# A change to a kernel

A Trainium2 kernel in raw Bass. Each change is traced through the code before it is run; then its result is given, and at the end why.

## The inputs

From the reference program:

~~~python
kernel_name = 'mk_adaln_ffn_d1_seqx_r2_9d275b'
~~~

The reference program's inputs, by name, type and shape:

~~~text
x: float32 [16, 512, 512]
fside_16xSxS_0: float32 [16, 512, 512]
cond_64: float32 [16, 64]
mask_BxS_bk0: bool [16, 512]
L0_cond_g_in: float32 [512]
L0_cond_null_attn_bias: float32 [16]
L0_cond_Wq: float32 [512, 1024]
L0_cond_Wkv: float32 [512, 128]
L0_cond_Wo: float32 [1024, 512]
L0_cond_g_out: float32 [512]
L0_ffn_norm_weight: float32 [512]
L0_ffn_router_weight: float32 [16, 512]
L0_ffn_router_bias: float32 [16]
L0_ffn_fc1_weight: float32 [16, 2048, 512]
L0_ffn_fc1_bias: float32 [16, 2048]
L0_ffn_fc2_weight: float32 [16, 512, 2048]
L0_ffn_fc2_bias: float32 [16, 512]
~~~

## The kernel

This version passes the check below. Parts that the changes do not touch are left out, as marked.

~~~python
from contextlib import ExitStack
import concourse.bass as bass
import concourse.mybir as mybir
from concourse.alu_op_type import AluOpType as ALU
F32 = mybir.dt.float32
F32R = mybir.dt.float32r
BF16 = mybir.dt.bfloat16
I32 = mybir.dt.int32
U32 = mybir.dt.uint32
U8 = mybir.dt.uint8
I16 = mybir.dt.int16
U16 = mybir.dt.uint16
ACT = mybir.ActivationFunctionType
AX_X = mybir.AxisListType.X
P = 128
B, S, D = 16, 512, 512
# ... lines 17 to 23 left out
CAP = N // E
# ... lines 25 to 70 left out
def make_lists(nc, ctx, io, keep):
    with ExitStack() as scope:
# ... lines 73 to 90 left out
        with nc.Block() as block:
            @block.sync
            def _(sp):
# ... lines 94 to 102 left out
            def _(pool):
# ... lines 104 to 126 left out
            def _(act):
# ... lines 128 to 142 left out
            def _(dve):
# ... lines 144 to 201 left out
def attend(nc, ctx, io, keep):
    with ExitStack() as scope:
# ... lines 204 to 243 left out
        bank = [scope.enter_context(nc.psum_tensor(f"attend_bank{n}", [P, 512], F32)) for n in range(8)]
# ... lines 245 to 320 left out
        with nc.Block() as block:
            @block.sync
            def _(sp):
# ... lines 324 to 414 left out
            def _(pool):
# ... lines 416 to 550 left out
            def _(act):
# ... lines 552 to 695 left out
            def _(dve):
# ... lines 697 to 923 left out
            def _(pe):
# ... lines 925 to 998 left out
                def keep_going(times, out):
                    for _ in range(times):
                        nc.tensor.transpose(out[:, 0:P], ident[:, :], ident[:, :])
                keep_going(55, bank[1])
                def turn(j, on, upto, edge):
# ... lines 1004 to 1035 left out
                    if on(0):
# ... lines 1037 to 1042 left out
                        if edge and j == 0:
                            keep_going(8, bank[1])
# ... lines 1045 to 1050 left out
                    if is_last(edge, on, -5):
                        keep_going(13, bank[0])
# ... lines 1053 to 1057 left out
                    if is_last(edge, on, -6):
                        keep_going(27, bank[0])
# ... lines 1060 to 1089 left out
                    if on(-6):
# ... lines 1091 to 1094 left out
                        if is_last(edge, on, -6):
                            keep_going(18, bank[0])
# ... lines 1097 to 1150 left out
        with nc.Block() as block:
            @block.sync
            def _(sp):
# ... lines 1154 to 1156 left out
            def _(pool):
# ... lines 1158 to 1160 left out
            def _(act):
# ... lines 1162 to 1164 left out
            def _(dve):
# ... lines 1166 to 1168 left out
            def _(pe):
                for s in cleared[4::5]:
                    pe.sem_clear(s)
def route_and_experts(nc, ctx, io, keep):
    HALF = CAP // 2
# ... lines 1174 to 1189 left out
    with ExitStack() as scope:
# ... lines 1191 to 1200 left out
        w1_lo = sb("w1_lo", [P, 2, 7, 2 * P], F32R)
# ... lines 1202 to 1207 left out
        p1_copy = sb("p1_copy", [P, HALF])
        p5_copy = sb("p5_copy", [P, HALF])
        u2_copy = sb("u2_copy", [P, HALF])
        x_hi = sb("x_hi", [P, 2, 7, 2, HALF], F32R)
        x_lo = sb("x_lo", [P, 2, 7, 2, HALF], F32R)
        x_raw = sb("x_raw", [P, 4, 2, HALF])
# ... lines 1214 to 1245 left out
        b_turn = bank("b_turn")
# ... lines 1247 to 1272 left out
        same_i, same, before = p1_copy[:, 0:P].bitcast(I32), p1_copy[:, P:2 * P], p5_copy[:, 0:P]
# ... lines 1274 to 1278 left out
        b_b11, b_b21, b_b12, b_b22 = b_y[0], b_y[1], b_b, b_turn
# ... lines 1280 to 1295 left out
        first_raw_ready, first_hi, first_lo, weight_step = sem("first_raw_ready"), sem("first_hi"), sem("first_lo"), sem("weight_step")
# ... lines 1297 to 1322 left out
        x_turned, x_raw_ready, t_ready = sem("x_turned"), sem("x_raw_ready"), sem("t_ready")
# ... lines 1324 to 1327 left out
        with nc.Block(no_gpsimd_drain=True) as block:
            @block.sync
            def _(sp):
# ... lines 1331 to 1378 left out
            def _(pool):
                def weight_sums(turn, g, slot):
                    pool.wait_ge(w1_in[slot], (turn + 1) * 16)
                    if not (isinstance(g, int) and g < 2):
                        pool.wait_ge(w1_lo_done, (g - 1) * 2)
                    alone(pool, passed)
                    a21, a11, a12, a22 = [w1_raw[:, slot, n, :] for n in range(4)]
                    s1, s2, s3, s4 = [s_raw[:, slot, n, :] for n in range(4)]
                    nc.gpsimd.tensor_tensor(s1, a21, a22, ALU.add).then_inc(s_done, 1)
                    nc.gpsimd.tensor_tensor(s3, a11, a21, ALU.subtract).then_inc(s_done, 1)
                    pool.wait_ge(s_done, g * 4 + 1)
                    nc.gpsimd.tensor_tensor(s2, s1, a11, ALU.subtract).then_inc(s_done, 1)
                    pool.wait_ge(s_done, g * 4 + 3)
                    nc.gpsimd.tensor_tensor(s4, a12, s2, ALU.subtract).then_inc(s_done, 1)
                def move_list(n):
                    pool.wait_ge(meta_in, n * CT * 16)
                    alone(pool, passed)
                    pool.wait_ge(list_ready, 2 * n)
                    alone(pool, passed)
                    pool.dma_start(ahead[:, :, :].rearrange("p f c -> p (f c)"),
                                   list_i[:, :, :, :].rearrange("a q f c -> a (q f c)").bitcast(U32)).then_inc(list_moved, 16)
                def fetch_meta(n):
                    if isinstance(n, int) and n == 0:
                        pool.wait_ge(meta_out, 16 * L)
                        pool.wait_ge(first_ids_ready, 2)
                    else:
                        pool.wait_ge(list_moved, n * 16)
                        alone(pool, passed)
                        pool.wait_ge(next_ready, 2 * n)
                    alone(pool, passed)
                    for c in range(CT):
                        pool.indirect_dma_start(rows_meta[:, c, :], None, keep["meta_dram"],
                                                bass.IndirectOffsetOnAxis(ahead[:, TOKEN, c:c + 1], 0)).then_inc(meta_in, 16)
                def fetch_rows(n):
                    first = isinstance(n, int) and n == 0
                    if first:
                        pool.wait_ge(first_ids_ready, 1)
                    else:
                        pool.wait_ge(list_moved, n * 16)
                        alone(pool, passed)
                        pool.wait_ge(x_turned, n * KD)
                    alone(pool, passed)
                    for c in range(CT):
                        pool.indirect_dma_start(rows[:, c, :], None, keep["xn_dram"],
                                                bass.IndirectOffsetOnAxis(ahead[:, SOURCE, c:c + 1], 0))\
                            .then_inc(first_rows[c] if first else rows_in, 16)
                def keep_ids(n):
                    nc.gpsimd.tensor_copy(next_ids[:, :], ahead[:, TOKEN, :]).then_inc(next_ready, 1)
                def adopt(n):
                    pool.wait_ge(next_ready, 2 * (n + 1))
                    alone(pool, passed)
                    nc.gpsimd.tensor_copy(ids[:, :], next_ids[:, :]).then_inc(ids_ready, 1)
                    nc.gpsimd.tensor_copy(weight[:, :], next_weight[:, :]).then_inc(weight_ready, 1)
                    pool.wait_ge(weight_ready, n + 1)
                    pool.wait_ge(ids_ready, n + 1)
                    alone(pool, passed)
                def add_rows(n):
                    for c in range(CT):
                        pool.wait_ge(y_scaled, n * CT + c + 1)
                        alone(pool, passed)
                        pool.indirect_dma_start(io["out"], bass.IndirectOffsetOnAxis(ids[:, c:c + 1], 0), y[:, c, :],
                                                None, compute_op=ALU.add).then_inc(y_added, 16)
                pool.iota(same_i, [[1, P]], base=P, channel_multiplier=-1).then_inc(same_int, 1)
                pool.memset(zero, 0.0).then_inc(iota_ready, 1)
                pool.memset(share[:, :], -(CAP + 1.0) / L).then_inc(iota_ready, 1)
                pool.iota(tile_id[:, :], [[1, J], [J, L]], base=0, channel_multiplier=0,
                          allow_small_or_imprecise_dtypes=True).then_inc(iota_ready, 1)
                pool.iota(part_id[:, :], [[1, 1]], base=0, channel_multiplier=1,
                          allow_small_or_imprecise_dtypes=True).then_inc(iota_ready, 1)
                pool.iota(ids_a[:, :], [[1, LA]], base=0, channel_multiplier=0,
                          allow_small_or_imprecise_dtypes=True).then_inc(iota_ready, 1)
                pool.iota(ids_b[:, :], [[2, LB]], base=1 - LB, channel_multiplier=0,
                          allow_small_or_imprecise_dtypes=True).then_inc(iota_ready, 1)
                pool.memset(pos_a[:, E:EP, :], -1.0).then_inc(iota_ready, 1)
                pool.memset(pos_b[:, E:EP, :], 0.0).then_inc(iota_ready, 1)
                pool.wait_ge(same_ready, 1)
                pool.affine_select(out=before, in_=same, compare_op=ALU.is_gt, fill=0.0, base=0,
                                   pattern=[[1, P]], channel_multiplier=-1).then_inc(before_ready, 1)
                pool.memset(spread_to[:, :, :], 1.0).then_inc(spread_ready, 1)
                pool.wait_ge(spread_ready, 1)
                pool.affine_select(out=spread_to[:, :, :], in_=spread_to[:, :, :], compare_op=ALU.is_equal, fill=0.0, base=0,
                                   pattern=[[-1, LB // CT], [1, P]], channel_multiplier=-(LB // CT)).then_inc(spread_ready, 1)
                pool.wait_ge(key_ready, 2)
# ... lines 1462 to 1468 stand in the diff
                weight_sums(1, 3, 1)
                pool.wait_ge(x_copied, 16)
                weight_sums(2, 4, 0)
                move_list(1)
                def of_expert(e):
                    first = isinstance(e, int)
                    fetch_rows(e + 1)
                    if first:
                        weight_sums(2, 5, 1)
                        fetch_meta(1)
                        adopt(0)
                    keep_ids(e + 1)
                    for q in range(4 if first else 3, Q + 2):
                        weight_sums(e * (Q // 2) + (q + 2) // 2, e * Q + (q + 2), q % 2)
                        if q == 7:
                            move_list(e + 2)
                        elif q == 8:
                            fetch_meta(e + 2)
                    add_rows(e)
                    weight_sums(e * (Q // 2) + (Q + 4) // 2, e * Q + (Q + 4), 0)
                    pool.wait_ge(y_added, (e + 1) * CT * 16)
                    adopt(e + 1)
                of_expert(0)
                with pool.Fori(1, E - 1) as e:
                    of_expert(e)
                for q in range(3, Q - 2):
                    weight_sums((E - 1) * (Q // 2) + (q + 2) // 2, (E - 1) * Q + q + 2, q % 2)
                add_rows(E - 1)
                pool.wait_ge(y_added, E * CT * 16)
                pool.wait_ge(meta_in, (E + 1) * CT * 16)
            @block.scalar
            def _(act):
                def split_w1_raw(turn, slot):
                    act.wait_ge(w1_in[slot], (turn + 1) * 16)
                    nc.scalar.activation(w1_hi[:, slot, 0:3, :], w1_raw[:, slot, 1:4, :], ACT.Copy).then_inc(w1_hi_done, 1)
                def split_w1_sums(g, slot):
                    act.wait_ge(s_done, (g + 1) * 4)
                    nc.scalar.activation(w1_hi[:, slot, 3:7, :], s_raw[:, slot, :, :], ACT.Copy)\
                        .then_inc(w1_hi_done, 1)
                def x_copy(n, k, source):
                    first = RAW_B12 if k < 2 else RAW_B22
                    act.wait_ge(x_turned, n * KD + k + 1)
                    nc.scalar.activation(x_raw[:, first:first + 2, k % 2, :],
                                         source[:, :].rearrange("p (b t) -> p b t", t=HALF), ACT.Copy)\
                        .then_inc(x_raw_ready, 1)
                def split_x_raw(n, side):
                    act.wait_ge(x_raw_ready, n * KD)
                    alone(act, passed)
                    nc.scalar.activation(side_of(x_hi, side, slice(B11, T1)),
                                         x_raw[:, RAW_B11:, :, :].rearrange("p b k t -> p (b k t)"), ACT.Copy)\
                        .then_inc(x_hi_ready, 1)
                def split_x_sums(n, side):
                    act.wait_ge(t_ready, (n + 1) * 8)
                    alone(act, passed)
                    nc.scalar.activation(side_of(x_hi, side, slice(T1, T4 + 1)),
                                         y[:, :, :].rearrange("p b n -> p (b n)"), ACT.Copy).then_inc(x_hi_ready, 1)
                def scale_row(n, c):
                    act.wait_ge(weight_ready, n + 1)
                    act.wait_ge(y_based, CT + n * CT + c + 1)
                    nc.scalar.activation(y[:, c, :], y[:, c, :], ACT.Copy, scale=weight[:, c:c + 1]).then_inc(y_scaled, 1)
                def last_bias(c):
                    act.wait_ge(weight_ready, E)
                    act.wait_ge(b2_in, E * 16)
                    nc.scalar.activation(y[:, c, :], b2[:, :], ACT.Copy, scale=weight[:, c:c + 1]).then_inc(bias_weighed, 1)
                def adopt_b1(e):
                    nc.scalar.activation(b1_now[:, :], b1[:, bass.ds(e, 1), :].rearrange("p o f -> p (o f)"), ACT.Copy)\
                        .then_inc(b1_ready, 1)
                def first_split(out, source):
                    nc.scalar.activation(side_of(x_hi, 0, slice(out, out + 1)), source, ACT.Copy).then_inc(first_hi, 1)
                def first_sum_split(out, ready):
                    act.wait_ge(t_ready, ready)
                    first_split(out, y[:, out - T1, :])
                def first_raw(out, source):
                    nc.scalar.activation(x_raw[:, out, :, :].rearrange("p k t -> p (k t)"), source, ACT.Copy)\
                        .then_inc(first_raw_ready, 1)
                def period(e, q, g, turn, ahead=True, begin=(), middle=(), end=()):
                    slot = q % 2
                    act.wait_ge(product_done, g * 7 + 1)
                    nc.scalar.activation(p1_copy[:, :], b_a[:, 0:HALF], ACT.Copy).then_inc(copy_done, 1)
                    for extra in begin:
                        extra()
                    act.wait_ge(product_done, 3 if isinstance(g, int) and g == 0 else g * 7 + 2)
                    nc.scalar.activation(p5_copy[:, :], b_b[:, 0:HALF], ACT.Copy).then_inc(copy_done, 1)
# ... lines 1552 to 1555 left out
                    nc.scalar.activation(u2_copy[:, :], b_a[:, 0:HALF], ACT.Copy).then_inc(copy_done, 1)
# ... lines 1557 to 1570 left out
                    nc.scalar.activation(h[:, 1, HALF:CAP], h[:, 1, HALF:CAP], ACT.Gelu,
                                         bias=b1_now[:, 2 * q + 1:2 * q + 2]).then_inc(gelu_done, 1)
                    act.wait_ge(product_done, g * 7 + 7)
                    nc.scalar.activation(h[:, 1, 0:HALF], b_a[:, 0:HALF], ACT.Gelu,
# ... lines 1575 to 1622 left out
                with act.Fori(0, E - 1) as e:
                    side = act.snap((e + 1) % 2)
                    for q in range(1, Q):
                        middle, end = (), ()
                        if q == 4:
                            middle = (lambda: x_copy(e + 1, 0, b_c),)
                            end = (lambda: x_copy(e + 1, 1, b_turn),)
                        elif q == 5:
                            middle = (lambda: x_copy(e + 1, 2, b_c),)
                            end = (lambda: x_copy(e + 1, 3, b_turn),)
# ... lines 1633 to 1645 left out
            def _(dve):
                def split_w1(g, slot, part):
                    dve.wait_ge(w1_hi_done, g * 2 + part + 1)
                    of, source = ((slice(0, 3), w1_raw[:, slot, 1:4, :]), (slice(3, 7), s_raw[:, slot, :, :]))[part]
                    nc.vector.tensor_tensor(w1_lo[:, slot, of, :], source, f32(w1_hi[:, slot, of, :]), ALU.subtract)\
                        .then_inc(w1_lo_done, 1)
                def digit(of, n, tiles, times):
                    return of[:, bass.ds(n, 1), tiles].rearrange("p o t -> p t o")\
                        .to_broadcast([P, tiles.stop - tiles.start, times])
# ... lines 1655 to 1699 left out
                def name_first():
                    dve.wait_ge(list_summed, 1)
                    nc.vector.tensor_copy(first_x[:, :, :].rearrange("a f b -> a (f b)"), b_turn[0:LA, 0:2 * LB]).then_inc(first_read, 1)
# ... lines 1703 to 1711 left out
                def name(n):
                    dve.wait_ge(list_summed, n + 1)
                    nc.vector.tensor_copy(name_odd[:, :], b_turn[LA:2 * LA, 2 * LB:4 * LB]).then_inc(name_ready, 1)
                    dve.wait_ge(name_ready, 3 * n - 2)
                    nc.vector.tensor_tensor(name_f[:, :], b_turn[0:LA, 0:2 * LB], name_odd[:, :], ALU.add).then_inc(name_ready, 1)
# ... lines 1717 to 1734 left out
                def x_sum(out, k, left, right):
                    nc.vector.tensor_tensor(y[:, out - T1, k * HALF:(k + 1) * HALF], left, right, ALU.subtract)\
                        .then_inc(t_ready, 1)
                def sum_at(n, k):
                    return y[:, n - T1, k * HALF:(k + 1) * HALF]
                def first_sum(out, left, right):
                    nc.vector.tensor_tensor(y[:, out - T1, :], left, right, ALU.subtract).then_inc(t_ready, 2)
                def first_low(out, source, ready):
                    dve.wait_ge(first_hi, ready)
                    nc.vector.tensor_tensor(side_of(x_lo, 0, slice(out, out + 1)), source,
                                            f32(side_of(x_hi, 0, slice(out, out + 1))), ALU.subtract).then_inc(first_lo, 1)
                def x_first(n, k, source):
                    dve.wait_ge(x_raw_ready, (n - 1) * KD + k + 1)
                    x_sum(T1, k, source[:, 0:HALF], x_raw[:, RAW_B11, k, :])
                def x_others(n, k, source):
                    dve.wait_ge(x_raw_ready, (n - 1) * KD + k + 3)
                    x_sum(T3, k, source[:, 0:HALF], x_raw[:, RAW_B12, k, :])
                    dve.wait_ge(t_ready, n * 8 + k + 1)
                    x_sum(T2, k, source[:, 0:HALF], sum_at(T1, k))
                    dve.wait_ge(t_ready, n * 8 + 4 + 3 * k)
                    x_sum(T4, k, source[:, HALF:CAP], sum_at(T2, k))
# ... lines 1756 to 1772 left out
                def period(q, g, ahead=True, middle=(), end=()):
# ... lines 1774 to 1779 left out
                    nc.vector.tensor_tensor(h[:, 0, 0:HALF], p1_copy[:, :], b_c[:, 0:HALF], ALU.add)\
# ... lines 1781 to 1786 left out
                    nc.vector.tensor_tensor(h[:, 0, HALF:CAP], u2_copy[:, :], b_b[:, 0:HALF], ALU.add)\
                        .then_inc(sum_done, 1)
                    dve.wait_ge(product_done, g * 7 + 6)
                    nc.vector.tensor_tensor(h[:, 1, HALF:CAP], p5_copy[:, :], b_a[:, 0:HALF], ALU.add)\
# ... lines 1791 to 1950 left out
                dve.wait_ge(first_raw_ready, 1)
                first_low(B11, raw_b11, 1)
                first_low(B21, b_b21[:, :], 2)
                dve.wait_ge(first_raw_ready, 2)
                first_sum(T1, raw_b12, raw_b11)
                dve.wait_ge(first_raw_ready, 3)
                dve.wait_ge(t_ready, 2)
# ... lines 1958 to 1960 left out
                dve.wait_ge(t_ready, 4)
# ... lines 1962 to 1969 left out
                def of_expert(e, side):
                    first = isinstance(e, int)
                    for q in range(1, Q):
# ... lines 1973 to 1987 left out
                        elif q == 4:
                            middle = (lambda: x_first(e + 1, 0, b_c),)
                            end = (lambda: x_first(e + 1, 1, b_turn),)
                            if first:
                                end += (lambda: hot(e + 2, 2), lambda: hot(e + 2, 3))
                        elif q == 5:
                            middle = (lambda: x_others(e + 1, 0, b_c),)
                            end = (lambda: x_others(e + 1, 1, b_turn),)
# ... lines 1996 to 2013 left out
            def _(pe):
                def make_list(n):
                    first = isinstance(n, int) and n == 0
                    if not first:
                        pe.wait_ge(hot_ready, 4 + n)
                        for t in range(0, NT, 2):
                            last = nc.tensor.matmul(b_turn[0:2 * LA, 0:4 * LB], hot_a[:, t:t + 2, :].rearrange("p t a -> p (t a)"),
                                                    named[:, t:t + 2, :, :].rearrange("p t f b -> p (t f b)"),
                                                    start=(t == 0), stop=(t == NT - 2))
                    for t in range(NT if first else 0):
                        if first and t % (NT // 2) == 0:
                            half = t // (NT // 2) + 1
                            if half == 2:
                                keep_going(6, b_c)
                            pe.wait_ge(hot_ready, 2 * half)
                            pe.wait_ge(first_part, half)
                        last = nc.tensor.matmul(b_turn[0:LA, 0:2 * LB], hot_a[:, t, :],
# ... lines 2031 to 2037 left out
                        last = nc.tensor.transpose(target[:, i * P:(i + 1) * P], rows[:, c, k * P:(k + 1) * P],
                                                   keep["ident"][:, :])
                    last.then_inc(x_turned, 1)
                def product(target, slot, w, side, x, first, last_in):
                    for k in range(2):
                        cols = slice(k * P, (k + 1) * P)
                        left_hi, left_lo = w1_hi[:, slot, w, cols], w1_lo[:, slot, w, cols]
                        right_hi = x_hi[:, bass.ds(side, 1), x, k, :].rearrange("p o t -> p (o t)")
                        right_lo = x_lo[:, bass.ds(side, 1), x, k, :].rearrange("p o t -> p (o t)")
                        for i, (left, right) in enumerate(((left_hi, right_hi), (left_hi, right_lo), (left_lo, right_hi))):
                            last = nc.tensor.matmul(target[:, 0:HALF], left, right, start=first and k == 0 and i == 0,
                                                    stop=last_in and k == 1 and i == 2, skip_group_check=True)
                    last.then_inc(product_done, 1)
                def fc2(e, q, f, c):
                    slot = q % 2
                    if f == 0 and q == 0:
                        pe.wait_ge(y_based, e * CT + c + 1)
                    cols = slice(c * P, (c + 1) * P)
                    last = matmul3(nc, b_y[c][:, :], (h_hi[:, slot, f, cols], h_lo[:, slot, f, cols]),
                                   (w2_hi[:, slot, f * D:(f + 1) * D], w2_lo[:, slot, f * D:(f + 1) * D]),
                                   q == 0 and f == 0, q == Q - 1 and f == 1)
                    if f == 1 and c == CT - 1:
                        last.then_inc(fc2_done, 1)
                    elif f == 1 and q == Q - 1:
                        last.then_inc(y_ready, 1)
                def fc2_first(e, q, g):
                    pe.wait_ge(w2_lo_done, g + 1)
                    pe.wait_ge(h_lo_done, g * 2 + 1)
                    fc2(e, q, 0, 0)
                    pe.wait_ge(h_lo_done, g * 2 + 2)
                    fc2(e, q, 1, 0)
                def period(e, q, g, side, rows=None, after_c0=None, after_p4=None, turned=None):
                    slot = q % 2
                    if rows is not None:
                        pe.wait_ge(gelu_done, g * 3)
                    if q == 0:
                        pe.wait_ge(x_lo_ready, (e - 1) * 2 + 1)
                    pe.wait_ge(w1_lo_done, g * 2 + 1)
                    product(b_a, slot, A11, side, B11, True, False)
                    if q == 0:
                        pe.wait_ge(x_lo_ready, (e - 1) * 2 + 2)
                    pe.wait_ge(w1_lo_done, g * 2 + 2)
                    product(b_b, slot, S1, side, T1, True, False)
                    if turned is not None:
                        turned()
                    product(b_c, slot, A12, side, B21, True, True)
                    if rows is not None:
                        fc2_first(rows[0], rows[1], g - 1)
                    pe.wait_ge(copy_done, g * 3 + 1)
                    product(b_a, slot, S2, side, T2, False, False)
                    if rows is not None:
                        fc2(*rows, 0, 1)
                    if after_c0 is not None:
                        after_c0()
                    pe.wait_ge(copy_done, g * 3 + 2)
                    product(b_b, slot, S4, side, B22, False, True)
                    pe.wait_ge(copy_done, g * 3 + 3)
                    product(b_a, slot, S3, side, T3, False, False)
                    if rows is not None:
                        fc2(*rows, 1, 1)
                        fc2(*rows, 0, 2)
                    pe.wait_ge(sum_done, g * 3 + 3)
                    product(b_a, slot, A22, side, T4, False, True)
                    if after_p4 is not None:
                        after_p4()
                    if rows is not None:
                        fc2(*rows, 1, 2)
                        fc2(*rows, 0, 3)
                        fc2(*rows, 1, 3)
                def turn_next(n, k, g):
                    if k % 2 == 0:
                        pe.wait_ge(sum_done, g * 3 + 1)
                    elif k == 1:
                        pe.wait_ge(list_ready, 2 * n)
                    else:
                        pe.wait_ge(t_ready, n * 8 + 2)
                    turn(n, k, b_c if k % 2 == 0 else b_turn)
                def list_after(n):
                    pe.wait_ge(t_ready, n * 8)
                    make_list(n)
                def keep_going(times, out):
                    for _ in range(times):
                        nc.tensor.matmul(out[:, 0:3 * P], same_r, whole, start=True, stop=True)
                whole = h_lo[:, 0, 0, 0:3 * P]
                for j in range(J):
                    if j % 4 == 0:
                        pe.wait_ge(lg_ready, j // 4 + 1)
                    last = nc.tensor.transpose(b_val[j // 4][:, (j % 4) * P:(j % 4 + 1) * P],
                                               lg[:, j * P:(j + 1) * P], keep["ident"][:, :])
                    if j % 4 == 3:
                        last.then_inc(val_turned, 1)
                pe.wait_ge(same_ready, 3)
                keep_going(16, b_turn)
                for n in range(ROUNDS):
                    pe.wait_ge(counted_a, 2 * (n + 1))
                    nc.tensor.matmul(b_met[:, 0:4], same_h, count_a[:, :], start=True, stop=False)
                    pe.wait_ge(counted_d, 2 * (n + 1))
                    nc.tensor.matmul(b_met[:, 0:4], same_r, count_d[:, :], start=False, stop=True).then_inc(summed, 1)
                    if n < ROUNDS - 1:
                        keep_going(11, b_turn)
                pe.wait_ge(before_ready, 1)
                pe.wait_ge(iota_ready, 8)
                nc.tensor.matmul(b_gt[:, 0:1], same, share[:, :], start=True, stop=False)
                nc.tensor.matmul(b_eq[:, 0:1], same, share[:, :], start=True, stop=False)
                keep_going(12, b_turn)
                pe.wait_ge(gt_ranked, 1)
                nc.tensor.matmul(b_gt[:, 0:1], before, rank_g[:, W - 1:W], start=False, stop=True).then_inc(gt_summed, 1)
                nc.tensor.matmul(b_eq[:, 0:1], same, rank_g[:, W - 1:W], start=False, stop=False)
                keep_going(8, b_turn)
                pe.wait_ge(eq_ranked, 1)
                nc.tensor.matmul(b_eq[:, 0:1], before, rank_e[:, W - 1:W], start=False, stop=True).then_inc(eq_summed, 1)
                keep_going(2, b_turn)
                pe.wait_ge(flag_ready, 1)
                for j in range(J):
                    nc.tensor.matmul(b_pos[j // 4][:, (j % 4) * P:(j % 4 + 1) * P], flag_g[:, j * P:(j + 1) * P],
                                     ident_r, start=j % 4 == 0, stop=False, skip_group_check=True)
                keep_going(3, b_turn)
                for j in range(J):
                    if j % 4 == 0:
                        pe.wait_ge(flag_ready, j // 4 + 2)
                    last = nc.tensor.matmul(b_pos[j // 4][:, (j % 4) * P:(j % 4 + 1) * P], flag_e[:, j * P:(j + 1) * P],
                                            ident_r, start=False, stop=j % 4 == 3, skip_group_check=True)
                    if j % 4 == 3:
                        last.then_inc(pos_turned, 1)
                pe.sem_inc(fc2_done, 1)
                keep_going(18, b_c)
                make_list(0)
                pe.wait_ge(spread_ready, 2)
                pe.wait_ge(first_read, 1)
                for n in range(LB // CT):
                    last = nc.tensor.matmul(b_spread[:, 0:2 * CT], spread_to[:, n, :], first_x[:, :, n * CT:(n + 1) * CT],
                                            start=n == 0, stop=n == LB // CT - 1)
                last.then_inc(first_spread, 1)
                keep_going(24, b_c)
                for c in range(CT):
                    if c > 0:
                        keep_going(3, b_c)
                    pe.wait_ge(first_rows[c], 16)
                    for k in range(KD):
                        target = ((b_b11, b_b21), (b_b12, b_b22))[c // 2][k // 2]
                        at = (k % 2) * HALF + (c % 2) * P
                        last = nc.tensor.transpose(target[:, at:at + P], rows[:, c, k * P:(k + 1) * P], keep["ident"][:, :])
                        if c % 2 == 1 and k % 2 == 1:
                            last.then_inc(x_turned, 1)
                pe.wait_ge(w1_lo_done, 1)
                pe.wait_ge(first_lo, 1)
# ... lines 2184 to 2192 stand in the diff
                pe.wait_ge(copy_done, 2)
                pe.wait_ge(first_lo, 5)
                product(b_b, 0, S4, 0, B22, False, True)
# ... lines 2196 to 2204 stand in the diff
                        after_c0, after_p4, turned = None, None, None
                        if first and q == 2:
                            after_c0 = lambda: make_list(1)
                        elif q in (4, 5):
                            after_c0 = lambda: turn_next(e + 1, (q - 4) * 2, e * Q + q)
                            if q == 5:
                                turned = lambda: pe.wait_ge(t_ready, (e + 1) * 8 + 1)
                            after_p4 = lambda: turn_next(e + 1, (q - 4) * 2 + 1, e * Q + q)
                        elif q == 6:
                            after_c0 = lambda: list_after(e + 2)
                            turned = lambda: pe.wait_ge(t_ready, (e + 1) * 8 + 5)
                        period(e, q, e * Q + q, side, (e, q - 1), after_c0, after_p4, turned)
                    period(e + 1, 0, e * Q + Q, next_side, (e, Q - 1))
                of_expert(0, 0, 1)
                with pe.Fori(1, E - 1) as e:
                    of_expert(e, pe.snap(e % 2), pe.snap((e + 1) % 2))
                for q in range(1, Q):
                    period(E - 1, q, (E - 1) * Q + q, (E - 1) % 2, (E - 1, q - 1))
                fc2_first(E - 1, Q - 1, G - 1)
                for c in range(1, CT):
                    for f in range(2):
                        fc2(E - 1, Q - 1, f, c)
def program(nc, io):
    ctx = ExitStack()
    with ctx:
        def sb(name, shape, dt=F32):
            return ctx.enter_context(nc.sbuf_tensor(name, shape, dt))
        keep = {
            "ident": sb("ident", [P, P]),
            "logits": sb("logits", [P, NT + 1, E]),
            "unseen": sb("unseen_tiles", [P, NT]),
            "xn_filled": ctx.enter_context(nc.semaphore("xn_filled")),
            "xn_dram": nc.dram_tensor("xn_dram", [(NT + 1) * P, D], F32).ap(),
            "meta_dram": nc.dram_tensor("meta_dram", [N, E], F32).ap(),
            "weight_dram": nc.dram_tensor("weight_dram", [4 * KO, P], F32).ap(),
            "kl_dram": nc.dram_tensor("kl_dram", [NPAIR, KCOLS], I32).ap(),
        }
        with ExitStack() as scope:
            def sa(name, shape, dt=F32):
                return scope.enter_context(nc.sbuf_tensor(name, shape, dt))
            keep |= {
                "half": sa("half", [P, 1]),
                "causal": sa("causal", [P, 2, P]),
                "hidden": sa("hidden", [P, NT + 1, P], BF16),
                "has_key": sa("has_key", [P, NT]),
                "kl": sa("kl_row", [1, NPAIR * KCOLS], I32),
                "wq_hi": sa("wq_hi", [P, KD, H * DH], F32R), "wq_lo": sa("wq_lo", [P, KD, H * DH], F32R),
                "wkv_hi": sa("wkv_hi", [P, KD, 3 * DH], F32R), "wkv_lo": sa("wkv_lo", [P, KD, 3 * DH], F32R),
                "wo_hi": sa("wo_hi", [P, KO, D], F32R), "wo_lo": sa("wo_lo", [P, KO, D], F32R),
                "null_k": sa("null_k_row", [P, DH]), "null_bias": sa("null_bias_row", [P, H]),
                "g_out": sa("g_out_row", [P, D]), "norm_w": sa("norm_w_row", [P, D]),
                "router_b": sa("router_b_row", [P, E]), "router_wT": sa("router_wT_sb", [P, KD, E]),
                "kl_i": sa("kl_i", [P, 2, KCOLS], I32), "kl_f": sa("kl_f", [P, 2, KCOLS]),
                "hit": sa("hit", [P, 2]), "g_col": sa("g_col", [P, KD]),
                "bias": sa("bias", [P, H, P]), "sc": sa("sc", [P, H, P]), "spread_w": sa("spread_w", [P, 2, KO, P]),
                "rows": sa("rows_y_xn", [P, 2, D]),
                "hi_done": scope.enter_context(nc.semaphore("hi_done")),
                "lo_done": scope.enter_context(nc.semaphore("lo_done")),
                "lists_done": scope.enter_context(nc.semaphore("lists_done")),
                "const_in": scope.enter_context(nc.semaphore("const_in")),
                "consts_ready": scope.enter_context(nc.semaphore("consts_ready")),
                "setup_step": scope.enter_context(nc.semaphore("setup_step")),
                "raw_in": [scope.enter_context(nc.semaphore(n)) for n in ("wkv_in", "wq_in")],
            }
            weights = keep["rows"][:, :, :].rearrange("p a d -> p (a d)")
            keep["wkv_raw"] = weights[:, 0:KD * 3 * DH].rearrange("p (k n) -> p k n", k=KD)
            keep["wq_raw"] = [keep[name][:, :, :].rearrange("p h j -> p (h j)").rearrange("p (k n) -> p k n", k=KD // 2)
                              for name in ("bias", "sc")]
            lists = keep["spread_w"][:, :, :, :].rearrange("p w g q -> p (w g q)").rearrange("p (n k) -> p n k", k=NT * QT)
            keep |= {name: lists[:, n, :] for n, name in enumerate(
                ("rank_k", "pairs", "key_tile", "bias_tile", "off_diag", "query_tile", "carry", "junk"))}
            keep["signals"] = {}
            for at, (name, n) in enumerate(ATTEND_SIGNALS.items()):
                holder = scope if at < CLEARED else ctx
                keep["signals"][name] = [holder.enter_context(nc.semaphore(f"attend_{name}{k}")) for k in range(n)]
            make_lists(nc, ctx, io, keep)
            attend(nc, ctx, io, keep)
        route_and_experts(nc, ctx, io, keep)
def kernel(x, fside_16xSxS_0, cond_64, mask_BxS_bk0, L0_cond_g_in, L0_cond_null_attn_bias, L0_cond_Wq,
           L0_cond_Wkv, L0_cond_Wo, L0_cond_g_out, L0_ffn_norm_weight, L0_ffn_router_weight,
# ... lines 2285 to 2322 left out
~~~

## The check

Each version is built for the chip and then run in the instruction-level simulator with its race detector on. The run must end, and the outputs must be finite and agree with the reference within bounds. A version can fail by a data race, a semaphore race, a deadlock, NaN or inf, wrong values, a read of memory that it has not written, or a refusal by the build. The simulator fills memory that was never written with NaN and refuses most reads of bytes that still belong to an earlier tile.

## Change 1, to the kernel above

~~~diff
--- before.py
+++ after.py
@@ -1462,7 +1462,7 @@
                 weight_sums(0, 0, 0)
                 weight_sums(0, 1, 1)
                 fetch_rows(0)
-                pool.wait_ge(t_ready, 8)
+                pool.wait_ge(first_lo, 7)
                 weight_sums(1, 2, 0)
                 fetch_meta(0)
                 keep_ids(0)
@@ -2184,9 +2184,13 @@
                 product(b_a, 0, A11, 0, B11, True, False)
                 pe.wait_ge(first_lo, 2)
                 product(b_c, 0, A12, 0, B21, True, True)
+                pe.wait_ge(first_raw_ready, 3)
+                keep_going(7, b_turn)
                 pe.wait_ge(w1_lo_done, 2)
                 pe.wait_ge(first_lo, 3)
                 product(b_b, 0, S1, 0, T1, True, False)
+                pe.wait_ge(first_hi, 5)
+                keep_going(4, b_turn)
                 pe.wait_ge(copy_done, 1)
                 pe.wait_ge(first_lo, 4)
                 product(b_a, 0, S2, 0, T2, False, False)
@@ -2196,9 +2200,11 @@
                 pe.wait_ge(copy_done, 3)
                 pe.wait_ge(first_lo, 6)
                 product(b_a, 0, S3, 0, T3, False, False)
+                keep_going(2, b_turn)
                 pe.wait_ge(sum_done, 3)
                 pe.wait_ge(first_lo, 7)
                 product(b_a, 0, A22, 0, T4, False, True)
+                keep_going(3, b_turn)
                 def of_expert(e, side, next_side):
                     first = isinstance(e, int)
                     for q in range(1, Q):
~~~

### Trace

1. Hunks in order.
 - Pool: `pool.wait_ge(t_ready, 8)` becomes `pool.wait_ge(first_lo, 7)`, ahead of `weight_sums(1, 2, 0)`.
 - PE: after the A12 product, a wait `first_raw_ready` 3 and `keep_going(7, b_turn)`.
 - PE: after the S1 product, a wait `first_hi` 5 and `keep_going(4, b_turn)`.
 - PE: after the S3 product, `keep_going(2, b_turn)`; after the A22 product, `keep_going(3, b_turn)`.
 - Each call runs `nc.tensor.matmul(out[:, 0:3 * P], same_r, whole, start=True, stop=True)` with `whole = h_lo[:, 0, 0, 0:3 * P]`. It writes columns 0..383 of bank `b_turn` and reads `same_r` and `h_lo` slot 0, f 0.

2. Pool wait. Does `first_lo` reach 7? PE already waits `first_lo` 7 before the A22 product, so the count exists. `first_low` is the only printed incrementer, on DVE. It needs `first_hi` from ACT, which for the sums needs `t_ready`. `weight_sums(1, 2, 0)` also keeps `pool.wait_ge(w1_lo_done, 2)` for slot 0. No printed DVE line before that count needs the Pool work behind the new wait; the middle lines of that prologue are left out. No cycle is visible.

3. Bank `b_turn`. It is also `b_b22`, holding transposed B22 in columns 0..511. Could `keep_going(7, b_turn)` overwrite B22 before its readers finish? `first_raw` copies a source into `x_raw` and increments `first_raw_ready`; DVE waits for count 3 before the sums after T1, consistent with 3 being the B22 copy. Whether the ACT split of B22 reads `b_turn` or `x_raw` is in left-out lines. The wait on `first_raw_ready` 3 covers the copy, and nothing printed shows a later reader of the bank in this stretch. This stays open without a finding.

4. Accumulation. `b_turn` is a separate bank from `b_a`, `b_b` and `b_c`. The Trainium skill's PSUM page says a first matmul clears bits over its own bank only, so the open groups in `b_a` and `b_b` survive. The dummies only write into `b_turn`, and the next printed PE user is `make_list(1)` at q 2, which begins with `start=(t == 0)`. That closes with the start flag.

5. Operands read. `h_lo` slot 0, f 0 is real data for g = 0: `fc2(e, q, 0, 0)` at q 0 uses `h_lo[:, slot, f, cols]` with slot 0, f 0, cols from 0, after `pe.wait_ge(h_lo_done, 1)`. So some engine must write those bytes for g = 0. Is that write ordered after every dummy read?
 - Earlier dummies come before product 1, so any wait on `product_done` of the first period covers them.
 - The 7 are followed by S1 (product 3) and the 4 by S2 (product 4). Since matmuls finish in program order, a consumer of the f 0 sums, which need S1, S2 and S4, follows them. Those reads close.

6. The 2 after S3. Counts: A11 1, A12 2, S1 3, S2 4, S4 5, S3 6. The f 0 hidden half needs `h[:, 0, 0:HALF]` from `p1_copy` plus `b_c`, and `h[:, 0, HALF:CAP]` from `u2_copy` plus `b_b`; `b_b` is final at 5. DVE's third sum waits `product_done` 6, which fires before these two matmuls finish. So f 0 data can go through Gelu and the split without waiting for product 7.

7. The 3 after A22. They come after product 7's increment and carry none. PE's next increment is product 8, in `period` for q 1. Would the f 0 write need product 8? `gelu_done` reaches 3 from `product_done` 7, and PE itself waits `gelu_done` 3 at the top of that period, so all Gelu inputs for g = 0 are ready by 7. Nothing printed holds the `h_lo` write back to 8. Its exact lines on DVE are left out.

8. Could `fc2_done` protect the slot? `pe.sem_inc(fc2_done, 1)` is issued before `keep_going(18, b_c)`, long before these reads, and the first `fc2` increment comes after `h_lo_done`. It cannot order the last dummies against the slot's first write.

9. Weighing. The strongest finding is a write-after-read on `h_lo[:, 0, 0, 0:384]`: the last three dummy matmuls, and likely the two before, read it while the g = 0 split may write it, with no printed semaphore between. The dummy result is discarded, so values would stay right; the detector would see the overlap. The remaining doubt is the unseen placement of the `h_lo` split, and less so the B22 split's source. A data race is forecast.

Verdict before the run: it fails with a data race (chance of passing: 27 in 100).

### Result

The version failed with a data race.

~~~text
RaceCondition: Single-core race (core 0)
WRITE(experts_h_lo) without proper synchronization with prior op READ(experts_h_lo) which is PE instruction #2933, but this WRITE is only synchronized with PE instructions through #2922.
Prior Instruction I-10746 :  PE Matmult out=[dt.float32@experts_b_turn_set:[[512, 128], [1, 384]]] in=[dt.float32r@experts_h_lo_set:[[2048, 128], [1, 384]], dt.float32r@experts_h_lo_set:[[2048, 128], [1, 128]]] start_tensor_calc=True stop_tensor_calc=True tile_size=(128, 128) tile_position=(0, 0) 
Current Instruction I-9295 : DVE TensorTensor wait:S[experts_h_hi_done]>=1 out=[dt.float32r@experts_h_lo_set:[[2048, 128], [1, 512]]] in=[dt.float32@experts_h_set:[[1024, 128], [1, 512]], dt.float32@experts_h_hi_set:[[2048, 128], [1, 512]]] op=AluOpType.subtract  update:S[experts_h_lo_done]++1
~~~

## Trying a fix

Steps 6, 7 and 9 found this. The prior READ #2933 is a late `b_turn` dummy; DVE's `h_lo` WRITE reaches only #2922, likely S3's last matmul, since 2 + 6 + 3 = 11. Both late groups need operands outside `h_lo`; `x_hi` side 0 supplies them without moving either group.

~~~diff
--- before.py
+++ after.py
@@ -2116,7 +2116,8 @@
                     pe.wait_ge(t_ready, n * 8)
                     make_list(n)
-                def keep_going(times, out):
+                def keep_going(times, out, source=None):
+                    left, right = (same_r, whole) if source is None else (source[:, 0:P], source[:, 0:3 * P])
                     for _ in range(times):
-                        nc.tensor.matmul(out[:, 0:3 * P], same_r, whole, start=True, stop=True)
+                        nc.tensor.matmul(out[:, 0:3 * P], left, right, start=True, stop=True)
                 whole = h_lo[:, 0, 0, 0:3 * P]
                 for j in range(J):
@@ -2201,9 +2202,10 @@
                 pe.wait_ge(first_lo, 6)
                 product(b_a, 0, S3, 0, T3, False, False)
-                keep_going(2, b_turn)
+                x_first_hi = x_hi[:, 0, B11, :, :].rearrange("p k t -> p (k t)")
+                keep_going(2, b_turn, x_first_hi)
                 pe.wait_ge(sum_done, 3)
                 pe.wait_ge(first_lo, 7)
                 product(b_a, 0, A22, 0, T4, False, True)
-                keep_going(3, b_turn)
+                keep_going(3, b_turn, x_first_hi)
                 def of_expert(e, side, next_side):
                     first = isinstance(e, int)
~~~

The five late dummies no longer read `h_lo`; the 7 and 4 stay before product 6, which the write already covers. `x_hi` for B11 is complete since product 1, and its side 0 is next rewritten for expert 2, after PE's later `x_turned` counts. No semaphore count or space total changes. Remaining doubts are a hidden reader of `b_turn` and the slicing of the new view; both look small. Chance of passing: 85 in 100.

The patched version passed the check.

The run confirms that the five late dummies were the fault: with their operands in `x_hi`, the check passes, though the patched version was not run on a chip. It does not separate the group of 2 from the group of 3, since both were patched together. The patch cures the conflict by removing the reads of `h_lo`, adds no wait, and gives up neither a dummy nor the Pool hunk. That #2922 ends S3 rests on the count 2 + 6 + 3 over the printed PE lines, taking the waits to have no numbers of their own; it stays an inference, as "likely" says. The DVE lines between the third sum's wait for `product_done` 6 and the `h_lo` write are left out. The message places both operands of the dummy in `experts_h_lo`, so `same_r` lies in that buffer too, and the patch replaces both. The printed lines also suggest issuing the five dummies before the S3 product, where `product_done` 6 would cover their reads; that was not run.

## Why change 1 failed

The rule, that an overlapping write by another engine must be ordered after each earlier read, directly or through a chain of waits, comes from the message. Before the change, the printed dummies that read `h_lo` all came before product 1, so any DVE wait on a product of the first period put the split after them. The change put dummy reads of `h_lo` behind the last PE instruction that the split's write is ordered after.

On a chip the dummy product is discarded: `make_list(1)` restarts `b_turn` with `start=(t == 0)`, and the write into `h_lo` is unaffected. Harm is therefore unlikely (not run).

The trace in hindsight. Steps 6 and 7 decided it: "f 0 data can go through Gelu and the split without waiting for product 7" agrees with where the message orders the write, and the three dummies after A22 carry no increment of their own. Step 9 ranked those three first and the two before as likely. Step 7 rested on left-out lines for the `h_lo` split; the message now prints that write and its `experts_h_hi_done` wait. Step 3's doubt about the B22 source was no named failure; the patched version still writes `b_turn` at that place after `first_raw_ready` 3, and passed. Step 2's lack of a cycle likewise stands, since the Pool wait remains in the patched version.

To carry over. When filler matmuls that read a borrowed buffer are added late in a phase, find that buffer's next writer and every wait, direct or through another engine, that orders it behind the reading engine; fillers that none of these waits covers are unordered reads even if their result is discarded.
